# A change to a kernel

A Trainium2 kernel in raw Bass. Each change is traced through the code before it is run; then its result is given, and at the end why.

## The inputs

The reference program's inputs, by name, type and shape:

~~~text
x: float32 [6250, 256]
src: int32 [200000]
dst: int32 [200000]
edge_weight: float32 [200000]
L0_gnn_weight: float32 [256, 256]
L0_gnn_bias: float32 [256]
L0_mix_Wq: float32 [256, 256]
L0_mix_bq: float32 [256]
L0_mix_Wk: float32 [256, 256]
L0_mix_bk: float32 [256]
L0_mix_Wv: float32 [256, 256]
L0_mix_bv: float32 [256]
L0_mix_Wo: float32 [256, 256]
L0_mix_bo: float32 [256]
L0_mix_W1: float32 [256, 1024]
L0_mix_b1: float32 [1024]
L0_mix_W2: float32 [1024, 256]
L0_mix_b2: float32 [256]
L0_mix_ln1_g: float32 [256]
L0_mix_ln1_b: float32 [256]
L0_mix_ln2_g: float32 [256]
L0_mix_ln2_b: float32 [256]
L0_ffn_gamma: float32 [256]
L0_ffn_beta: float32 [256]
L0_ffn_Wr: float32 [256, 8]
L0_ffn_br: float32 [8]
L0_ffn_W1: float32 [8, 256, 512]
L0_ffn_b1: float32 [8, 512]
L0_ffn_W2: float32 [8, 512, 256]
L0_ffn_b2: float32 [8, 256]
~~~

## The kernel

This version passes the check below. Parts that the changes do not touch are left out, as marked.

~~~python
import concourse.bass as bass
from concourse import mybir
from contextlib import ExitStack
F32 = mybir.dt.float32
BF16 = mybir.dt.bfloat16
F16 = mybir.dt.float16
F32R = mybir.dt.float32r
I32 = mybir.dt.int32
I16 = mybir.dt.int16
U32 = mybir.dt.uint32
ALU = mybir.AluOpType
ACT = mybir.ActivationFunctionType
AX = mybir.AxisListType.X
ds = bass.ds
P = 128
N = 6250
NE = 200000
D = 256
# ... lines 19 to 23 left out
E = 8
H = 512
HC = H // P
EPS = 1e-5
NB = -(-N // P)
LASTN = N - (NB - 1) * P
GB = 4
FULL = NB // GB
assert NB == FULL * GB + 1
EDGE_COLS = NE // P
TAILE = NE - P * EDGE_COLS
JT = 7
CH = 8
STREAMS = 2
BATCH = JT * CH
NQ = -(-(EDGE_COLS + 1) // BATCH)
ECP = NQ * BATCH
PAIRS = NQ // 2
# ... lines 42 to 52 stand in the diff
MROWS = NB + DUP
assert MROWS == 56
ROOM = STREAMS * (RUN - 1)
HALF = 8
UNITS = HALF // 2
NG = (NE + NB * (ROOM + P - 1)) // P
STEPS_G = -(-NG // HALF)
NG = STEPS_G * HALF
ROWS = 4
HOTS = 3
AHEAD_HOT = HOTS - 1
AHEAD_LOW = AHEAD_HOT + 1
WIN = 8
NWIN = -(-STEPS_G // WIN)
NPART = 4
WT = WIN * HALF
FIRST = 2 * HALF
NSLOT = NG * P
# ... lines 71 to 76 left out
assert KP * RUN <= DUMP
# ... lines 78 to 104 left out
def wait(eng, sem, value, passed=None):
# ... lines 106 to 109 left out
class Chain:
    def __init__(self, eng, sem, passed=None):
        self.eng, self.sem, self.base, self.off, self.k, self.passed = eng, sem, 0, 0, 0, passed
    def __call__(self, ins, apart=False):
        self.k += 1
        ins.then_inc(self.sem, 1)
        (wait_apart if apart else wait)(self.eng, self.sem, self.off + (self.base + self.k), self.passed)
# ... lines 117 to 147 left out
WHOLE = float(1 << 23)
def program(nc, x, src, dst, edge_weight, gnn_w, gnn_b, Wq, bq, Wk, bk, Wv, bv, Wo, bo,
# ... lines 150 to 156 left out
    with ctx:
        def sem(name):
            return ctx.enter_context(nc.semaphore(name))
        def alloc(stack, name, shape, dt=F32):
            return stack.enter_context(nc.sbuf_tensor(name, shape, dt))
# ... lines 162 to 184 left out
        stats = alloc(early, "stats", [P, GB, 6])
        gmv = alloc(early, "gmv", [P, GB, 2])
        grs = alloc(early, "grs", [P, GB])
        fmv = alloc(early, "fmv", [P, GB, 2])
        frs = alloc(early, "frs", [P, GB])
        gspan = alloc(early, "gspan", [P, 2, NB])
        gcol = alloc(early, "gcol", [P, 1])
        sorting = ExitStack()
        tri_bf = alloc(sorting, "tri_bf", [P, P], BF16)
        ones_bf = alloc(sorting, "ones_bf", [P, P], BF16)
        ident_h = alloc(sorting, "ident_h", [P, P], F16)
        digit_h = alloc(sorting, "digit_h", [P, P], F16)
        iota_b = alloc(sorting, "iota_b", [P, NB, CH], BF16)
        iota_k = alloc(sorting, "iota_k", [P, KP, CH], BF16)
        iota_r = alloc(sorting, "iota_r", [P, RUN, CH], BF16)
        before = alloc(sorting, "before", [P, JT, JT, CH], BF16)
        fresh = alloc(sorting, "fresh", [P, CH, NB + 1])
        k16 = alloc(sorting, "k16", [P, 2])
        zeros = alloc(sorting, "zeros", [P, ZEROS], BF16)
        bkt = alloc(sorting, "bkt", [P, ECP], BF16)
        fields = alloc(sorting, "fields", [P, NQ * JT, NF, CH], BF16)
        raw = ExitStack()
        ea = alloc(raw, "ea", [P, ECP])
# ... lines 208 to 221 stand in the diff
        gint = alloc(sorting, "gint", [P, NB], I32)
        runs = alloc(sorting, "runs", [P, STREAMS, NB + 1])
        runs_i = alloc(sorting, "runs_i", [P, 3, STREAMS, NB + 1], I32)
        runs_h = alloc(sorting, "runs_h", [P, 2, STREAMS, NB + 1], F16)
        nrun = alloc(sorting, "nrun", [P, CH, NB + 1], F32)
        first = alloc(sorting, "first", [P, CH, NB + 1])
        shift = alloc(sorting, "shift", [P, CH, NB + 1])
        reach = alloc(sorting, "reach", [P, CH, NB + 1])
        top_shift = alloc(sorting, "top_shift", [P, CH])
        rank = alloc(sorting, "rank", [P, NB, CH], F16)
        pos_i = alloc(sorting, "pos_i", [P, BATCH], I32)
        low_i = alloc(sorting, "low_i", [P, BATCH], I32)
        low_b = alloc(sorting, "low_b", [P, BATCH], BF16)
        high_b = alloc(sorting, "high_b", [P, BATCH], BF16)
        xin = alloc(sorting, "xin", [P, GB, D])
        xn1 = alloc(sorting, "xn1", [P, GB, D])
        xnT1 = alloc(sorting, "xnT1", [P, KC, GB * P])
        shift1 = alloc(sorting, "shift1", [P, GB])
        sup_sb = alloc(sorting, "sup_sb", [P, GB, D])
        tally = alloc(sorting, "tally", [P, NQ * CH, NB], F16)
        flags = alloc(sorting, "flags", [P, KEPT, JT * NB * CH], BF16)
        blank = alloc(sorting, "blank", [P, ZW0 // RECW, RECW], BF16)
        sorting.close()
        dest_i = alloc(early, "dest_i", [P, NG], I32)
        raws = [alloc(early, f"raws{a}", [P, WT, RECW], BF16) for a in range(2)]
        t_bits = alloc(early, "t_bits", [P, 3, WT], I32)
        t_dst = [alloc(early, f"t_dst{a}", [P, WT], I32) for a in range(2)]
# ... lines 249 to 255 left out
        apart = alloc(early, "apart", [P, 432 - E * HC])
# ... lines 257 to 281 left out
        tok_all = alloc(late, "tok_all", [P, NB], I32)
# ... lines 283 to 302 left out
        pos_r = [alloc(late, f"pos_r{r}", [P, TOPK, GB], I32) for r in range(ZB)]
        tail_f = alloc(late, "tail_f", [P, E])
        tail_i = alloc(late, "tail_i", [P, E], I32)
        filled_i = alloc(late, "filled_i", [P, E], I32)
# ... lines 307 to 314 left out
        expert_i = alloc(late, "expert_i", [P, NPAIR], I32)
        row_i = alloc(late, "row_i", [P, NPAIR], I32)
        b1_sel = [alloc(late, f"b1_sel{q}", [P, HC]) for q in range(2)]
        y_w = [alloc(late, f"y_w{q}", [P, 2, D]) for q in range(2)]
        zt = [alloc(late, f"zt{r}", [P, 2, ZW]) for r in range(RING)]
        zt_t = [alloc(late, f"zt_t{q}", [P, KC, PT]) for q in range(2)]
        h_t = [alloc(late, f"h_t{q}", [P, HC, PT]) for q in range(2)]
        w1_sel = [alloc(late, f"w1_sel{q}", [P, KC * H]) for q in range(2)]
        b2_b = alloc(late, "b2_b", [P, E, D])
        below = alloc(late, "below", [P, 435])
        w_all = alloc(late, "w_all", [P, E, 2, HC * D])
        y = [work[:, k, :].rearrange("p (t d) -> p t d", d=D) for k in range(3)]
        xb = [work[:, 3 + k, :].rearrange("p (t d) -> p t d", d=D) for k in range(2)]
        late.close()
        edges_in = sem("edges_in")
        x_in = sem("x_in")
        mixw_in = sem("mixw_in")
        slots_zero = sem("slots_zero")
        consts = sem("consts")
        pool_seq = sem("pool_seq")
# ... lines 335 to 341 stand in the diff
        dst_done = sem("dst_done")
        z_ready = sem("z_ready")
        oh_done = sem("oh_done")
        oh_read = sem("oh_read")
        tot_done = sem("tot_done")
        gspan_done = sem("gspan_done")
        gcol_done = sem("gcol_done")
        idx_done = sem("idx_done")
        t1v_done = sem("t1v_done")
        op_done = sem("op_done")
        sorted_ = sem("sorted")
        rec_done = sem("rec_done")
        var_done = sem("var_done")
        std_done = sem("std_done")
        xn_done = sem("xn_done")
        tr_done = sem("tr_done")
        trc_done = sem("trc_done")
# ... lines 359 to 456 left out
        SCAT_ALL = NQ * CH // STREAMS * 16
        STORES = 16 * (FULL + 1)
        EARLY = (3, 4, 6, 7)
        LATER = (5, 0, 1, 2)
        def flagged(q, k, kept):
            if kept:
                return flags[:, ds(q, 1), :].rearrange("p a (j b c) -> p (a j) b c", b=NB, c=CH)
            return onehot[k][:, :, :, :]
        def converted(s):
            return 1 if s * HALF < FIRST else s // WIN + 2
        def blocks(g):
            return GB if g < FULL else 1
        def stores_before(g, k):
            return 16 * len(range(k, g + 1, 3))
        def sends_before(g, k):
            return sum(16 * TOPK * blocks(n) for n in range(k, g + 1, ZB))
        def needed(k):
            return k + LEAD - 2 if k < STEPS else FULL
        block = ctx.enter_context(nc.Block())
        @block.sync
# ... lines 477 to 486 stand in the diff
                else:
                    sp.dma_start(to[0:LASTN, 0, :], x[FULL * GB * P:N, :]).then_inc(done, 16)
            load_x(xin, 0, GB, x_in)
            for w, a in ((wg_sb[:, :, :], gnn_w), (wkv_sb[:, :, 0:D], Wk), (wkv_sb[:, :, D:2 * D], Wv),
                         (wq_sb[:, :, :], Wq), (wo_sb[:, :, :], Wo), (w1_sb[:, :, :], W1), (w2_sb[:, :, :], W2)):
                sp.dma_start(w, a.rearrange("(c p) n -> p c n", p=P)).then_inc(mixw_in, 16)
            for n, a in enumerate((bo, b2, ln1_g, ln1_b, ln2_g, ln2_b, gnn_b)):
                sp.dma_start(row_b[:, n, :], a.partition_broadcast(P)).then_inc(mixw_in, 16)
            sp.dma_start(bkv_b[:, 0:D], bk.partition_broadcast(P)).then_inc(mixw_in, 16)
            sp.dma_start(bkv_b[:, D:2 * D], bv.partition_broadcast(P)).then_inc(mixw_in, 16)
            with nc.allow_non_contiguous_dma(reason="bias columns, a few kilobytes"):
                sp.dma_start(bq_col[:, :], bq.rearrange("(c p) -> p c", p=P)).then_inc(mixw_in, 16)
                sp.dma_start(b1_col[:, :], b1.rearrange("(c p) -> p c", p=P)).then_inc(mixw_in, 16)
            with sp.Fori(1, FULL) as g:
                sp.wait_ge(xn_done, g)
                load_x(xin, g, GB, x_in)
            sp.wait_ge(xn_done, FULL)
            load_x(xin, FULL, 1, x_in)
            sp.wait_ge(op_done, KEPT)
            sp.wait_ge(oh_read, NQ + KEPT)
# ... lines 507 to 527 left out
            def load_rows(to, a, g, done):
                row = g * (GB * P)
                sp.dma_start(to[:, 0:blocks(g), :], a[row:row + blocks(g) * P, :].rearrange("(t p) d -> p t d", p=P)).then_inc(done, 16)
# ... lines 531 to 633 left out
        def _(pool):
# ... lines 635 to 638 left out
            seq(pool.memset(digit_h[:, :], float(DIGIT)))
            seq(pool.memset(ones[:, :], 1.0))
            seq(pool.memset(blank[:, :, :], 0.0))
            pool.iota(blank[:, :, :].rearrange("p t c -> p (t c)").bitcast(I16).rearrange("p (t c) -> p t c", c=RECW)[:, :, RECW - 1],
# ... lines 643 to 651 left out
            pool.iota(k16[:, 0:1], [[0, 1]], base=0, channel_multiplier=1, allow_small_or_imprecise_dtypes=True)
            pool.iota(iota_b[:, :, :], [[1, NB], [0, CH]], base=0, channel_multiplier=0,
                      allow_small_or_imprecise_dtypes=True).then_inc(consts, 1)
            pool.affine_select(out=ident[:, :], in_=ones[:, :], compare_op=ALU.is_equal, fill=0.0, base=0,
                               pattern=[[-1, P]], channel_multiplier=1)
            pool.iota(iota_k[:, :, :], [[RUN, KP], [0, CH]], base=0, channel_multiplier=0, allow_small_or_imprecise_dtypes=True)
            pool.iota(iota_r[:, :, :], [[1, RUN], [0, CH]], base=0, channel_multiplier=0, allow_small_or_imprecise_dtypes=True)
            pool.memset(before[:, :, :, :], 0.0)
            seq(pool.memset(fresh[:, :, :], 1.0))
            for j in range(1, JT):
                pool.memset(before[:, j, 0:j, :], 1.0)
            pool.memset(fresh[:, :, 0:1], 0.0)
            pool.memset(nrun[:, :, 0:1], 0.0)
            for s in range(STREAMS):
                pool.memset(runs[:, s, NB:NB + 1], float(NSLOT + s * DUMP))
            bv3 = blockones[:, :].rearrange("p (h d) -> p h d", d=DH)
            seq(pool.affine_select(out=bv3, in_=ones[:, :].rearrange("p (h d) -> p h d", d=DH), compare_op=ALU.is_ge,
# ... lines 669 to 674 stand in the diff
                for c in range(CH):
                    s = c % STREAMS
                    if c % (CH // 2) == 0:
                        wait_apart(pool, rec_done, q * 2 + (c // (CH // 2) + 1), pool_passed)
                    if c >= STREAMS or not (isinstance(q, int) and q == 0):
                        wait_apart(pool, scattered[s], q * (16 * CH // STREAMS) + 16 * (c // STREAMS), pool_passed)
                    pool.indirect_dma_start(
                        out=slots, out_offset=bass.IndirectOffsetOnAxis(ap=st_pos[k][0:KP, c:c + 1], axis=0),
                        in_=rec[k][0:KP, c, :, :].rearrange("p r f -> p (r f)"), in_offset=None).then_inc(scattered[s], 16)
            def pair(i, nb, nxt, kept):
                for k in range(2):
                    scatter(i * 2 + k, k)
            over_sort(pool, None, 0, pair)
            for s in range(STREAMS):
                pool.wait_ge(scattered[s], SCAT_ALL)
            pool.wait_ge(sup_stored, STORES)
            pool.memset(nought[:, :], 0.0)
# ... lines 692 to 708 left out
            for t in range(2):
                pool.iota(empty[:, t, TOK:TOK + 1].bitcast(I32), [[0, 1]], base=NB * P + t, channel_multiplier=2)
# ... lines 711 to 728 left out
            def add_pair(i):
# ... lines 730 to 737 left out
                for t in range(2):
                    pool.indirect_dma_start(
                        out=out, out_offset=bass.IndirectOffsetOnAxis(ap=zt[i % RING][:, t, TOK:TOK + 1].bitcast(I32), axis=0),
# ... lines 741 to 760 left out
        def _(pe):
# ... lines 762 to 771 left out
            def add_counts(i, kept):
                for k in range(2):
                    pe.wait_ge(oh_done, i * 2 + (k + 1))
                    for j in range(JT):
                        last = pe.matmul(ps[k][:, 0:NB * CH], lhsT=ones_bf[:, :], rhs=flat(i * 2 + k, k, j, kept),
                                         start=(j == 0), stop=(j == JT - 1))
# ... lines 778 to 783 left out
            sum_tally(NQ - 1)
# ... lines 785 to 788 left out
            def transposes(nb, source, banks, done):
                for c in range(KC):
                    for j in range(nb):
                        last = pe.transpose(ps[banks[c]][:, j * P:(j + 1) * P], source[:, j, c * P:(c + 1) * P], ident[:, :])
                last.then_inc(done, 1)
# ... lines 794 to 811 left out
            def ranks(q, k, kept):
# ... lines 813 to 817 left out
                if not kept:
                    pe.wait_ge(oh_done, q + (NQ + 1 - KEPT))
                for j in range(JT):
                    last = pe.matmul(ps[1][:, 0:NB * CH], lhsT=tri_bf[:, :], rhs=flat(q, k, j, kept), start=(j == 0), stop=(j == JT - 1))
                last.then_inc(oh_read, 1)
            def sort(q, k, halves=(0, 1)):
                if 0 in halves:
                    pe.wait_ge(op_done, q + 1)
                for c in range(halves[0] * (CH // 2), halves[-1] * (CH // 2) + CH // 2):
                    half, o = c // (CH // 2), c % (CH // 2) * (RUN * NF)
                    if o == 0 and not (isinstance(q, int) and q == 0):
                        pe.wait_ge(rec_done, q * 2 + (half - 1))
                    for j in range(JT):
                        last = pe.matmul(ps[2 + half][:, o:o + RUN * NF], lhsT=piece[:, j, :, c], rhs=spread[:, j, :, :, c],
                                         start=(j == 0), stop=(j == JT - 1))
# ... lines 833 to 1063 left out
                    e = up(i)
                if i + 1 < NPAIR:
                    tz(i + 1)
                if j == 2 and n <= FULL:
                    routes(n, blocks(n))
                if i:
                    down(i - 1, before_e)
                if j == 1 and n <= FULL:
                    turned(n, blocks(n))
                if j == 3 and n <= FULL:
                    ranked(n, blocks(n))
                before_e = e
        @block.scalar
        def _(act):
            act.wait_ge(z_ready, 2)
            for k in range(ZERO_DMAS):
                act.dma_start(slots[0:NSLOT, :].rearrange("(p a t) c -> a p (t c)", p=P, a=ZERO_DMAS)[k, :, :],
                              blank[:, :, :].rearrange("p t c -> p (t c)")).then_inc(slots_zero, 16)
# ... lines 1082 to 1094 stand in the diff
                act.wait_ge(wait, n + 1)
                for c in range(KC):
                    last = act.activation(to[:, c, 0:T], ps[banks[c]][:, 0:T], ACT.Copy)
                last.then_inc(done, 1)
            def pack(q, k):
                for half in range(2):
                    act.wait_ge(sorted_, q * 2 + (half + 1))
                    if half == 0 and not (isinstance(q, int) and q < 2):
                        for s in range(STREAMS):
                            act.wait_ge(scattered[s], q * (16 * CH // STREAMS) - 16 * CH // STREAMS)
                    act.activation(rec[k][0:KP, half * (CH // 2):(half + 1) * (CH // 2), :, :],
                                   ps[2 + half][0:KP, 0:CH // 2 * RUN * NF].rearrange("p (c r f) -> p c r f", r=RUN, f=NF),
                                   ACT.Copy).then_inc(rec_done, 1)
            def count(q):
                if not (isinstance(q, int) and q == 0):
                    act.wait_ge(t1v_done, q)
                act.activation(nrun[:, :, 1:NB + 1], tally[:, ds(q * CH, CH), :], ACT.Copy,
                               bias=(RUN - 1) / (2.0 * RUN), scale=1.0 / RUN).then_inc(parted, 1)
# ... lines 1113 to 1123 left out
            def deviate(i, nb):
                act.wait_ge(var_done, i + 1)
                act.activation(frs[:, 0:nb], fmv[:, 0:nb, 1], ACT.Sqrt, bias=eps_col[:, 0:1]).then_inc(std_done, 1)
            def normalise(i, nb):
# ... lines 1128 to 1130 left out
                for j in range(nb):
                    last = act.activation(xn1[:, j, :], xin[:, j, :], ACT.Identity, bias=shift1[:, j:j + 1], scale=frs[:, j:j + 1])
                last.then_inc(xn_done, 1)
            def pair(i, nb, nxt, kept):
                if not (isinstance(i, int) and i == 0):
                    pack(i * 2 - 1, 1)
                count(i * 2 + 1)
                if nb > 1:
                    take(i, 1, nb)
                    take(i, 2, nb)
                    take(i, 3, nb)
                if nxt:
                    deviate(i + 1, nxt)
                pack(i * 2, 0)
                if nxt:
                    normalise(i + 1, nxt)
                if nb or nxt:
                    count(i * 2 + 2)
# ... lines 1149 to 1156 stand in the diff
            over_sort(act, None, 0, pair)
            pack(NQ - 1, 1)
            def weigh_edges(s):
                a, h, o = s // WIN % 2, s % 2, s % HOTS
                act.wait_ge(is_low_done, s + 1)
                act.wait_ge(conv_done, converted(s))
                if s >= HOTS:
                    act.wait_ge(summed, (s - HOTS + 1) * UNITS)
                for k in range(HALF):
                    col = s % WIN * HALF + k
                    last = act.activation(hot[o][:, k, :], is_low[h][:, :, k], ACT.Copy, scale=t_w[a][:, col:col + 1])
                last.then_inc(hot_done, 1)
            def keys(b):
                if b >= 2:
                    act.wait_ge(acc_done, b - 1)
                act.wait_ge(kraw_done, b + 1)
                act.activation(vaug[:, b % 2, :, 0:P], ps[6][:, D:2 * D].rearrange("p (c e) -> p c e", c=KC), ACT.Copy).then_inc(v_read, 1)
# ... lines 1174 to 1178 left out
            for s in range(STEPS_G):
# ... lines 1180 to 1185 left out
                for g in range(FULL + 1):
# ... lines 1187 to 1203 left out
                    if l == 14:
                        act.wait_ge(var2_done, g + 1)
                        act.activation(frs[:, 0:nb], fmv[:, 0:nb, 1], ACT.Sqrt, bias=eps_col[:, 0:1]).then_inc(std2_done, 1)
# ... lines 1207 to 1259 left out
            z_turned(0)
            for i in range(NPAIR):
                k, j, n = i // STEP, i % STEP, i // STEP + LEAD
                if i + 1 < NPAIR:
                    take_up(i + 1)
                gelu(i)
                if i + 1 < NPAIR:
                    z_turned(i + 1)
                if i == 0:
                    deviation(LEAD)
                if j == 1 and n <= FULL:
                    turned(n)
                if j == 3 and n <= FULL:
                    odds(n)
                if j == 2 and n < FULL:
                    deviation(n + 1)
        @block.vector
# ... lines 1277 to 1302 stand in the diff
                    dve.wait_ge(oh_read, n - 1)
                dve.tensor_tensor(out=flagged(q, k, kept),
# ... lines 1305 to 1311 stand in the diff
            seq(dve.tensor_tensor(out=gcount[:, :], in0=tot[:, 0, :], in1=tot[:, 1, :], op=ALU.add))
            seq(dve.tensor_scalar(out=gint[:, :], in0=gcount[:, :], scalar1=float(ROOM + P - 1), scalar2=None, op0=ALU.add))
            seq(dve.tensor_scalar(out=gint[:, :], in0=gint[:, :], scalar1=P.bit_length() - 1, scalar2=None, op0=ALU.logical_shift_right))
            seq(dve.tensor_copy(out=gcount[:, :], in_=gint[:, :]))
            seq(dve.tensor_tensor_scan(out=gspan[:, 0, :], data0=ones[:, 0:NB], data1=gcount[:, :], initial=0.0,
                                       op0=ALU.mult, op1=ALU.add))
            dve.tensor_tensor(out=gspan[:, 1, :], in0=gspan[:, 0, :], in1=gcount[:, :], op=ALU.subtract).then_inc(gspan_done, 1)
            dve.wait_ge(gspan_done, 1)
            dve.wait_ge(consts, 2)
            seq(dve.tensor_scalar(out=runs[:, 0, 0:NB], in0=gspan[:, 1, :], scalar1=float(P), scalar2=None, op0=ALU.mult))
            seq(dve.scalar_tensor_tensor(out=runs[:, 1, 0:NB], in0=tot[:, 0, :], scalar=float(RUN - 1), in1=runs[:, 0, 0:NB],
                                         op0=ALU.add, op1=ALU.add))
            seq(dve.tensor_copy(out=runs_i[:, 0, :, :], in_=runs[:, :, :]))
            dve.tensor_scalar(out=runs_i[:, 1, :, :], in0=runs_i[:, 0, :, :], scalar1=DIGIT - 1, scalar2=None, op0=ALU.bitwise_and)
            seq(dve.tensor_scalar(out=runs_i[:, 2, :, :], in0=runs_i[:, 0, :, :], scalar1=DIGIT.bit_length() - 1, scalar2=None,
                                  op0=ALU.logical_shift_right))
            dve.tensor_copy(out=runs_h[:, :, :, :], in_=runs_i[:, 1:3, :, :]).then_inc(starts_done, 1)
            dve.wait_ge(gcol_done, 1)
# ... lines 1330 to 1332 left out
            def locate(q):
                dve.wait_ge(counted, q + 1)
                seq(dve.tensor_tensor_scan(out=first[:, :, :].rearrange("p c b -> p (c b)"),
                                           data0=fresh[:, :, :].rearrange("p c b -> p (c b)"),
                                           data1=nrun[:, :, :].bitcast(I16).rearrange("p c (b h) -> p (c b) h", h=2)[:, :, 0],
                                           initial=0.0, op0=ALU.mult, op1=ALU.add))
                dve.wait_ge(runs_done, q + 1)
                seq(dve.scalar_tensor_tensor(out=shift[:, :, :], in0=first[:, :, :], scalar=-float(RUN),
                                             in1=ps[0][:, 0:CH * (NB + 1)].rearrange("p (c b) -> p c b", b=NB + 1),
                                             op0=ALU.mult, op1=ALU.add))
                seq(dve.scalar_tensor_tensor(out=reach[:, :, :], in0=first[:, :, :], scalar=k16[:, 0:1], in1=shift[:, :, :],
                                             op0=ALU.is_le, op1=ALU.mult))
# ... lines 1345 to 1351 left out
            def position(q, k, kept):
                b3 = bkt[:, ds(q * BATCH, BATCH)].rearrange("p (j c) -> p j c", c=CH)
                dve.tensor_tensor(out=same[:, :, :, :], in0=b3[:, :, None, :].to_broadcast([P, JT, JT, CH]),
                                  in1=b3[:, None, :, :].to_broadcast([P, JT, JT, CH]), op=ALU.is_equal)
                dve.wait_ge(oh_read, q + (NQ + 1))
                dve.scalar_tensor_tensor(out=rank[:, :, :], in0=first[:, :, 0:NB].rearrange("p c b -> p b c"), scalar=float(RUN),
                                         in1=ps[1][:, 0:NB * CH].rearrange("p (b c) -> p b c", c=CH),
                                         op0=ALU.mult, op1=ALU.add).then_inc(t1v_done, 1)
                dve.wait_ge(t1v_done, q + 1)
                seq(dve.tensor_tensor(out=marks[:, :, 0:NB, :], in0=flagged(q, k, kept),
                                      in1=rank[:, None, :, :].to_broadcast([P, JT, NB, CH]), op=ALU.mult))
                seq(dve.tensor_tensor(out=marks[:, :, NB:MROWS, :], in0=same[:, :, :, :], in1=before[:, :, :, :], op=ALU.mult))
                for w in (28, 14, 7):
                    seq(dve.tensor_tensor(out=marks[:, :, 0:w, :], in0=marks[:, :, 0:w, :], in1=marks[:, :, w:2 * w, :], op=ALU.add))
                with nc.allow_low_precision(reason="whole numbers below 2048"):
                    seq(dve.tensor_reduce(out=pos_i[:, :].rearrange("p (j c) -> p j c", c=CH),
                                          in_=marks[:, :, 0:7, :].rearrange("p j b c -> p j c b"), axis=AX, op=ALU.add))
                seq(dve.tensor_scalar(out=low_i[:, :], in0=pos_i[:, :], scalar1=RUN - 1, scalar2=None, op0=ALU.bitwise_and))
                dve.tensor_tensor(out=high_b[:, :], in0=pos_i[:, :], in1=low_i[:, :], op=ALU.subtract)
                seq(dve.tensor_copy(out=low_b[:, :], in_=low_i[:, :]))
            def spread_out(q, k):
                if not (isinstance(q, int) and q == 0):
                    dve.wait_ge(sorted_, q * 2)
                low3, high3 = [a[:, :].rearrange("p (j c) -> p j c", c=CH)[:, :, None, :] for a in (low_b, high_b)]
                seq(dve.tensor_tensor(out=place[:, :, :, :], in0=low3.to_broadcast([P, JT, RUN, CH]),
                                      in1=iota_r[:, None, :, :].to_broadcast([P, JT, RUN, CH]), op=ALU.is_equal))
                dve.tensor_tensor(out=piece[:, :, 0:KP, :], in0=high3.to_broadcast([P, JT, KP, CH]),
                                  in1=iota_k[:, None, :, :].to_broadcast([P, JT, KP, CH]), op=ALU.is_equal)
                dve.tensor_tensor(out=spread[:, :, :, :, :].rearrange("p j r f c -> p (j r) f c"),
# ... lines 1381 to 1393 stand in the diff
                dve.tensor_copy(out=mv[:, ds(i * GB, nb), :], in_=fmv[:, 0:nb, :])
                dve.tensor_copy(out=rstd[:, ds(i * GB, nb)], in_=frs[:, 0:nb])
                dve.scalar_tensor_tensor(out=shift1[:, 0:nb], in0=fmv[:, 0:nb, 0], scalar=-1.0, in1=frs[:, 0:nb],
                                         op0=ALU.mult, op1=ALU.mult).then_inc(scale_done, 1)
            def pair(i, nb, nxt, kept):
                if not kept:
                    flag(i * 2 + 1, 1, i * 2 + (NQ + 1))
                locate(i * 2)
                position(i * 2, 0, kept)
                spread_out(i * 2, 0)
                name_places(i * 2, 0)
                if nxt:
                    dve.wait_ge(x_in, i * 16 + 32)
                    moments(xin, nxt, fmv, var_done)
                if (nb or nxt) and kept < 2:
                    flag(i * 2 + 2, 0, i * 2 + (NQ + 2))
                locate(i * 2 + 1)
                if nxt:
                    normalise(i + 1, nxt)
                position(i * 2 + 1, 1, kept)
# ... lines 1414 to 1424 stand in the diff
                dve.wait_ge(kvacc_done, 1)
                for c in range(KC):
                    o = c * (P + 4)
                    seq(dve.tensor_copy(out=ksum[:, c:c + 1], in_=ps[7][:, o + P:o + P + 1]))
                    seq(dve.scalar_tensor_tensor(out=kvbd[:, c, :], in0=bkv_b[:, D + c * P:D + (c + 1) * P], scalar=ksum[:, c:c + 1],
                                                 in1=ps[7][:, o:o + P], op0=ALU.mult, op1=ALU.add))
                    dve.tensor_tensor(out=kvbd[:, c, :], in0=kvbd[:, c, :], in1=blockones[:, :], op=ALU.mult)
                for c in range(KC):
                    last = dve.tensor_scalar(out=ksel[:, c, :], in0=blockones[:, :], scalar1=ksum[:, c:c + 1], scalar2=None, op0=ALU.mult)
                last.then_inc(kvbd_done, 1)
            def wide(row, nb):
                return row_b[:, row:row + 1, :].to_broadcast([P, nb, D])
            def convert(w, lo=0, hi=WT):
                a, n = w % 2, min(hi, NG - w * WT)
                words = raws[a][:, :, :].rearrange("p t c -> p (t c)").bitcast(I32).rearrange("p (t c) -> p t c", c=2)
                w_word, word = words[:, lo:n, 0], words[:, lo:n, 1]
                bits = [t_bits[:, k, lo:n] for k in range(3)]
                weight = t_w[a][:, lo:n].bitcast(I32)
# ... lines 1443 to 1448 left out
                dve.tensor_scalar(out=t_dst[a][:, lo:n], in0=word, scalar1=16, scalar2=0x1FFF, op0=ALU.logical_shift_right,
                                  op1=ALU.bitwise_and).then_inc(dst_done, 1)
                dve.tensor_scalar(out=bits[0], in0=word, scalar1=P - 1, scalar2=None, op0=ALU.bitwise_and)
                dve.tensor_scalar(out=bits[1], in0=word, scalar1=6, scalar2=0x6000, op0=ALU.logical_shift_left, op1=ALU.bitwise_and)
                dve.tensor_scalar(out=bits[2], in0=word, scalar1=9, scalar2=29, op0=ALU.logical_shift_right, op1=ALU.logical_shift_left)
                seq(dve.tensor_scalar(out=weight, in0=w_word, scalar1=LOW_BITS, scalar2=None, op0=ALU.bitwise_and))
                dve.tensor_copy(out=t_low[a][:, lo:n], in_=bits[0])
                seq(dve.tensor_tensor(out=weight, in0=weight, in1=bits[1], op=ALU.bitwise_or))
                seq(dve.tensor_tensor(out=weight, in0=weight, in1=bits[2], op=ALU.bitwise_or))
# ... lines 1458 to 1478 left out
            def widen_keys(g):
# ... lines 1480 to 1482 left out
                for j in range(blocks(g)):
                    b = g * GB + j
                    last = dve.tensor_scalar(out=xn[:, j, :], in0=xa[:, j, :], scalar1=mv[:, b, 0:1], scalar2=rstd[:, b:b + 1],
                                             op0=ALU.subtract, op1=ALU.mult)
# ... lines 1487 to 1496 left out
            def widen(n, nb):
# ... lines 1498 to 1500 left out
                for j in range(nb):
                    b = n * GB + j
                    last = dve.tensor_scalar(out=xn[:, j, :], in0=xa[:, j, :], scalar1=mv[:, b, 0:1], scalar2=rstd[:, b:b + 1],
                                             op0=ALU.subtract, op1=ALU.mult)
# ... lines 1505 to 1522 left out
            def weigh_heads(n, nb, step):
# ... lines 1524 to 1530 left out
                else:
                    seq(dve.reciprocal(out=attnT[:, 1, 0:T], in_=attnT[:, 1, 0:T]))
                    for hh in range(KC):
                        last = dve.tensor_tensor(out=attnT[:, hh, 0:T], in0=ps[6 + hh][:, 0:T], in1=attnT[:, hh, 0:T], op=ALU.mult)
# ... lines 1535 to 1541 left out
            def layer_norm(n, nb, t, m, r, std_ready, rows_gb, to):
                dve.wait_ge(std_ready, n + 1)
                seq(dve.reciprocal(out=r[:, 0:nb], in_=r[:, 0:nb]))
                for j in range(nb):
                    last = dve.scalar_tensor_tensor(out=t[:, j, :], in0=t[:, j, :], scalar=m[:, j, 0:1], in1=row_b[:, rows_gb[0], :],
                                                    op0=ALU.subtract, op1=ALU.mult)
                seq(last)
                for j in range(nb):
                    last = dve.scalar_tensor_tensor(out=to[:, j, :], in0=t[:, j, :], scalar=r[:, j:j + 1], in1=row_b[:, rows_gb[1], :],
                                                    op0=ALU.mult, op1=ALU.add)
                return last
            def finish(g, nb):
                seq(layer_norm(g, nb, fin, fmv, frs, std2_done, (4, 5), fin))
# ... lines 1555 to 1576 left out
            for s in range(STEPS_G):
# ... lines 1578 to 1589 left out
                for g in range(FULL + 1):
# ... lines 1591 to 1596 left out
                    if l == 14:
                        dve.wait_ge(fin_read, g + 1)
                        moments(fin, nb, fmv, var2_done)
# ... lines 1600 to 1609 left out
                    if l == 6:
                        dve.wait_ge(wo_done, g + 1)
                        seq(add_halves(nb, tmp, xn, 4))
                        moments(tmp, nb, gmv, var1_done)
# ... lines 1614 to 1626 left out
            def spread_of(g):
                k, nb = g % 3, blocks(g)
                wait_apart(dve, v_done, g + 1, dve_passed)
                for j in range(nb):
                    last = dve.bn_stats(out=lstats[:, j, :], in_=y[k][:, j, :])
                seq(last, apart=True)
                for j in range(nb):
                    last = dve.bn_aggr(out=lmv[:, g % 2, j, :], in_=lstats[:, j, :])
                seq(last)
                dve.tensor_scalar(out=lrs[:, g % 2, 0:nb], in0=lmv[:, g % 2, 0:nb, 1], scalar1=1.0 + EPS, scalar2=EPS * EPS,
                                  op0=ALU.mult, op1=ALU.add).then_inc(var_t, 1)
            def norm(g):
# ... lines 1639 to 1644 left out
                for j in range(nb):
                    last = dve.scalar_tensor_tensor(out=z[:, j, 0:D], in0=y[g % 3][:, j, :], scalar=lmv[:, k, j, 0:1],
                                                    in1=lrow_b[:, 0, :], op0=ALU.subtract, op1=ALU.mult)
                seq(last)
                for j in range(nb):
                    last = dve.scalar_tensor_tensor(out=z[:, j, 0:D], in0=z[:, j, 0:D], scalar=lrs[:, k, j:j + 1],
                                                    in1=lrow_b[:, 1, :], op0=ALU.mult, op1=ALU.add)
                last.then_inc(z_done, 1)
            def prefer(n):
                nb = blocks(n)
                dve.wait_ge(logit_done, n + 1)
                seq(dve.tensor_tensor(out=logit[:, 0:nb, :], in0=ps[6][:, 0:nb * E].rearrange("p (t e) -> p t e", e=E),
                                      in1=br_b[:, None, :].to_broadcast([P, nb, E]), op=ALU.add), apart=True)
                for j in range(nb):
                    last = dve.max(out=top[:, j, :], in_=logit[:, j, :])
                seq(last, apart=True)
# ... lines 1661 to 1673 left out
            def weigh_shares(n):
# ... lines 1675 to 1678 left out
                seq(dve.tensor_tensor(out=gw[:, 0:nb, 3], in0=gw[:, 0:nb, 1], in1=gw[:, 0:nb, 2], op=ALU.mult))
                for m in range(TOPK):
                    last = dve.tensor_tensor(out=share[:, m, 0:nb, :], in0=chosen[:, m, 0:nb, :],
                                             in1=gw[:, 0:nb, 2 + m:3 + m].to_broadcast([P, nb, E]), op=ALU.mult)
                seq(last)
                dve.tensor_tensor(out=z[:, 0:nb, D:D + E], in0=share[:, 0, 0:nb, :], in1=share[:, 1, 0:nb, :], op=ALU.add)
                dve.tensor_copy(out=z[:, 0:nb, TOK].bitcast(I32), in_=tok_all[:, n * GB:n * GB + nb])
            def settle(n):
# ... lines 1687 to 1693 left out
                for m in range(TOPK):
                    last = dve.tensor_tensor(out=pick[:, m, 0:nb, :], in0=chosen[:, m, 0:nb, :], in1=rowpos[:, 0:nb, :], op=ALU.mult)
# ... lines 1696 to 1698 left out
            def list_pairs(first, last):
                n, partial = last - first, last == NPAIR
                seq(dve.tensor_tensor(out=filled_i[:, :], in0=run[:, 0, :], in1=first_row[:, :], op=ALU.subtract))
                if partial:
                    seq(dve.tensor_scalar(out=filled_i[:, :], in0=filled_i[:, :], scalar1=float(PT - 1), scalar2=None, op0=ALU.add))
                seq(dve.tensor_scalar(out=filled_i[:, :], in0=filled_i[:, :], scalar1=PT.bit_length() - 1, scalar2=None,
                                      op0=ALU.logical_shift_right))
                seq(dve.tensor_tensor_scan(out=ends[:, :], data0=ones[:, 0:E], data1=filled_i[:, :], initial=0.0, op0=ALU.mult, op1=ALU.add))
                seq(dve.tensor_tensor(out=ends[:, :], in0=ends[:, :], in1=taken[:, :], op=ALU.subtract))
                dve.scalar_tensor_tensor(out=taken[:, :], in0=ends[:, :], scalar=float(STEP), in1=taken[:, :], op0=ALU.min, op1=ALU.add)
                seq(dve.tensor_tensor(out=start[:, :], in0=filled_i[:, :], in1=ends[:, :], op=ALU.subtract))
                seq(dve.scalar_tensor_tensor(out=start[:, :], in0=start[:, :], scalar=float(PT), in1=first_row[:, :], op0=ALU.mult, op1=ALU.add))
# ... lines 1711 to 1714 left out
                seq(dve.tensor_tensor(out=past[:, 0:n, :], in0=past[:, 0:n, :], in1=leap[:, None, :].to_broadcast([P, n, E]), op=ALU.mult))
# ... lines 1716 to 1718 left out
                dve.tensor_scalar(out=row_i[:, first:last], in0=hops[:, 0:n], scalar1=float(E * CAP), scalar2=None, op0=ALU.min)
                dve.tensor_scalar(out=expert_i[:, first:last], in0=count_e[:, 0:n], scalar1=float(E - 1), scalar2=None,
# ... lines 1721 to 1727 left out
            dve.tensor_scalar(out=step_row[:, :], in0=iota_row[:, 0:NPAIR - LAST], scalar1=float(PT), scalar2=None, op0=ALU.mult)
            dve.memset(taken[:, :], 0.0)
            dve.memset(leap[:, E - 1:E], float(E * CAP))
# ... lines 1731 to 1768 left out
            def weigh(i, e):
# ... lines 1770 to 1775 left out
                for t in range(2):
                    last = dve.tensor_scalar(out=y_w[q][:, t, :], in0=y_w[q][:, t, :], scalar1=zt[i % RING][:, t, D:D + E][:, ds(e, 1)],
                                             scalar2=None, op0=ALU.mult)
# ... lines 1779 to 1809 left out
_NAMES = ["x", "src", "dst", "edge_weight", "L0_gnn_weight", "L0_gnn_bias", "L0_mix_Wq", "L0_mix_bq", "L0_mix_Wk",
# ... lines 1811 to 1827 left out
~~~

## The check

Each version is built for the chip and then run in the instruction-level simulator with its race detector on. The run must end, and the outputs must be finite and agree with the reference within bounds. A version can fail by a data race, a semaphore race, a deadlock, NaN or inf, wrong values, a read of memory that it has not written, or a refusal by the build. The simulator fills memory that was never written with NaN and refuses most reads of bytes that still belong to an earlier tile. The race detector takes semaphore waits and drains, with what follows from them, as order. Queue order serves between TensorE's matmuls and transposes, except in the row-tile case below; on another engine it does not order a compute instruction's write after an earlier compute instruction's read, whatever the distance. It also counts as data races, when nothing orders them, two engines on one PSUM bank and 32-partition quadrant, reads included; two matmuls from different row tiles of one tiling mode into one bank and quadrant; and two Pool instructions in which different Q7 cores both read or both write the same 16 partitions, the cores being counted from each operand's start partition. A wait on an engine's compute instruction covers its earlier compute instructions. Most reads of SBUF or PSUM bytes last written under another tensor's name are refused, padding included.

## Change 1, to the kernel above

~~~diff
--- before.py
+++ after.py
@@ -42,11 +42,13 @@
 assert NQ == 2 * PAIRS and PAIRS == FULL + 2
 NOWHERE = 60 * P
 KEPT = 10
+SPLIT_FROM = NQ - 3 * 4 - 2
 RUN = 16
 KP = 104
 NF = 4
 RECW = NF
 MARK = 0x20002000
+MARK_HALF = MARK >> 16
 LOW_BITS = 0x1FFF9FFF
 assert (JT * P + NB * (RUN - 1)) // RUN <= KP
 DUP = JT
@@ -208,14 +210,15 @@
         eb = alloc(raw, "eb", [P, ECP])
         ec = alloc(raw, "ec", [P, ECP])
         ed = alloc(raw, "ed", [P, ECP])
+        ee = alloc(raw, "ee", [P, ECP])
         raw.close()
         marks = alloc(sorting, "marks", [P, JT, MROWS, CH], F16)
         piece = alloc(sorting, "piece", [P, JT, P, CH], BF16)
         spread = alloc(sorting, "spread", [P, JT, RUN, NF, CH], BF16)
-        onehot = [alloc(sorting, f"onehot{k}", [P, JT, NB, CH], BF16) for k in range(2)]
         place = alloc(sorting, "place", [P, JT, RUN, CH], BF16)
         same = alloc(sorting, "same", [P, JT, JT, CH], BF16)
         rec = [alloc(sorting, f"rec{k}", [P, CH, RUN, RECW], BF16) for k in range(2)]
+        onehot = [alloc(sorting, f"onehot{k}", [P, JT, NB, CH], BF16) for k in range(2)]
         st_pos = [alloc(sorting, f"st_pos{k}", [P, CH], I32) for k in range(2)]
         tot = alloc(sorting, "tot", [P, STREAMS, NB])
         gcount = alloc(sorting, "gcount", [P, NB])
@@ -335,7 +338,7 @@
         dve_seq = sem("dve_seq")
         pool_passed = sem("pool_passed")
         dve_passed = sem("dve_passed")
-        sp_passed = sem("sp_passed")
+        src_in = sem("src_in")
         e_ready = sem("e_ready")
         words_done = sem("words_done")
         fields_done = sem("fields_done")
@@ -477,10 +480,11 @@
         def _(sp):
             split = P * EDGE_COLS
             sp.wait_ge(e_ready, 1)
-            for buf, a in ((eb[:, :].bitcast(I32), src), (ea[:, :].bitcast(I32), dst), (ec[:, :], edge_weight)):
-                sp.dma_start(buf[:, 0:EDGE_COLS], a[0:split].rearrange("(p j) -> p j", p=P)).then_inc(edges_in, 16)
+            for buf, a, done in ((eb[:, :].bitcast(I32), src, src_in), (ea[:, :].bitcast(I32), dst, edges_in),
+                                 (ec[:, :], edge_weight, edges_in)):
+                sp.dma_start(buf[:, 0:EDGE_COLS], a[0:split].rearrange("(p j) -> p j", p=P)).then_inc(done, 16)
                 with nc.allow_non_contiguous_dma(reason="the edges left over, one a partition"):
-                    sp.dma_start(buf[0:TAILE, EDGE_COLS:EDGE_COLS + 1], a[split:NE].rearrange("(p j) -> p j", j=1)).then_inc(edges_in, 16)
+                    sp.dma_start(buf[0:TAILE, EDGE_COLS:EDGE_COLS + 1], a[split:NE].rearrange("(p j) -> p j", j=1)).then_inc(done, 16)
             def load_x(to, g, nb, done):
                 if nb == GB:
                     sp.dma_start(to[:, :, :], x[ds(g * (GB * P), GB * P), :].rearrange("(t p) d -> p t d", p=P)).then_inc(done, 16)
@@ -669,6 +673,22 @@
                                    fill=0.0, base=0, pattern=[[-DH, P // DH], [0, DH]], channel_multiplier=1))
             pool.affine_select(out=bv3, in_=bv3, compare_op=ALU.is_ge, fill=0.0, base=DH - 1,
                                pattern=[[DH, P // DH], [0, DH]], channel_multiplier=-1).then_inc(consts, 1)
+            srci, dsti, shifted, parts = [e[:, :].bitcast(I32) for e in (eb, ea, ed, ee)]
+            dst_halves = ea[:, :].bitcast(I16).rearrange("p (j h) -> p h j", h=2)
+            pool.wait_ge(src_in, 16 * 2)
+            pool.wait_ge(dve_seq, 2)
+            seq(pool.tensor_scalar(out=shifted, in0=shifted, scalar1=-float(P), scalar2=float(MARK_HALF), op0=ALU.mult, op1=ALU.add))
+            pool.tensor_tensor(out=shifted, in0=shifted, in1=srci, op=ALU.add).then_inc(words_done, 1)
+            pool.wait_ge(edges_in, 16 * 4)
+            seq(pool.tensor_scalar(out=dst_halves[:, 1, :], in0=dsti, scalar1=float(MARK_HALF), scalar2=None, op0=ALU.add))
+            pool.wait_ge(words_done, 2)
+            seq(pool.tensor_tensor(out=shifted, in0=shifted, in1=parts, op=ALU.add))
+            seq(pool.tensor_tensor(out=shifted, in0=shifted, in1=srci, op=ALU.add))
+            seq(pool.tensor_copy(out=dst_halves[:, 0, :], in_=shifted))
+            seq(pool.memset(ec[TAILE:P, EDGE_COLS:EDGE_COLS + 1], 0.0))
+            seq(pool.memset(ec[:, EDGE_COLS + 1:ECP], 0.0))
+            seq(pool.memset(ea[TAILE:P, EDGE_COLS:EDGE_COLS + 1], 0.0))
+            pool.memset(ea[:, EDGE_COLS + 1:ECP], 0.0).then_inc(words_done, 1)
             pool.wait_ge(slots_zero, 16 * ZERO_DMAS)
             def scatter(q, k):
                 wait_apart(pool, idx_done, q + 1, pool_passed)
@@ -1082,13 +1102,14 @@
             def split_fields(f):
                 halves = (ec, ea)[f // 2][:, :].bitcast(BF16).rearrange("p (n c h) -> p h n c", c=CH, h=2)
                 act.activation(fields[:, :, f, :], halves[:, f % 2, :, :], ACT.Copy).then_inc(fields_done, 1)
-            act.wait_ge(words_done, 1)
             for q in range(NQ):
                 act.wait_ge(oh_read, q + 1)
                 act.activation(tally[:, q * CH:(q + 1) * CH, :], ps[q % 2][:, 0:NB * CH].rearrange("p (b c) -> p c b", c=CH),
                                ACT.Copy).then_inc(tallied, 1)
-                if q % 4 == 2 and q // 4 < NF:
-                    split_fields(q // 4)
+                if q == SPLIT_FROM:
+                    act.wait_ge(words_done, 3)
+                if q >= SPLIT_FROM and (q - SPLIT_FROM) % 3 == 0 and (q - SPLIT_FROM) // 3 < NF:
+                    split_fields((q - SPLIT_FROM) // 3)
             act.wait_ge(tallied, NQ)
             def copy_transposed(n, nb, banks, wait, to, done):
                 T = nb * P
@@ -1149,8 +1170,8 @@
                 if nxt:
                     copy_transposed(i + 1, nxt, (4, 7), tr_done, xnT1, trc_done)
                     take(i + 1, 0, nxt)
+            deviate(0, GB)
             count(0)
-            deviate(0, GB)
             normalise(0, GB)
             copy_transposed(0, GB, (4, 7), tr_done, xnT1, trc_done)
             take(0, 0, GB)
@@ -1277,26 +1298,20 @@
         def _(dve):
             seq = Chain(dve, dve_seq, dve_passed)
             srci, dsti, shifted = [e[:, :].bitcast(I32) for e in (eb, ea, ed)]
+            def moments(source, nb, m, done):
+                for j in range(nb):
+                    last = dve.bn_stats(out=stats[:, j, :], in_=source[:, j, :])
+                seq(last, apart=True)
+                for j in range(nb):
+                    last = dve.bn_aggr(out=m[:, j, :], in_=stats[:, j, :])
+                last.then_inc(done, 1)
             dve.memset(srci[:, EDGE_COLS:ECP], NOWHERE)
             dve.memset(dsti[:, EDGE_COLS:ECP], 0)
             dve.memset(ec[:, EDGE_COLS:ECP], 0.0).then_inc(e_ready, 1)
             dve.memset(eps_col[:, :], EPS)
-            dve.wait_ge(edges_in, 16 * 6)
-            weight = ec[:, :].bitcast(I32)
+            dve.wait_ge(src_in, 16 * 2)
             seq(dve.tensor_scalar(out=shifted, in0=srci, scalar1=7, scalar2=None, op0=ALU.logical_shift_right))
             seq(dve.tensor_copy(out=bkt[:, :], in_=shifted))
-            dve.tensor_scalar(out=srci, in0=srci, scalar1=P - 1, scalar2=None, op0=ALU.bitwise_and)
-            dve.tensor_scalar(out=dsti, in0=dsti, scalar1=16, scalar2=MARK, op0=ALU.logical_shift_left, op1=ALU.bitwise_or)
-            seq(dve.tensor_scalar(out=shifted, in0=weight, scalar1=6, scalar2=0x180, op0=ALU.logical_shift_right, op1=ALU.bitwise_and))
-            seq(dve.tensor_tensor(out=dsti, in0=dsti, in1=srci, op=ALU.bitwise_or))
-            dve.tensor_scalar(out=srci, in0=weight, scalar1=20, scalar2=0xE00, op0=ALU.logical_shift_right, op1=ALU.bitwise_and)
-            seq(dve.tensor_tensor(out=dsti, in0=dsti, in1=shifted, op=ALU.bitwise_or))
-            seq(dve.tensor_tensor(out=dsti, in0=dsti, in1=srci, op=ALU.bitwise_or))
-            seq(dve.tensor_scalar(out=weight, in0=weight, scalar1=LOW_BITS, scalar2=MARK, op0=ALU.bitwise_and, op1=ALU.bitwise_or))
-            for word in (ec, ea):
-                dve.memset(word[TAILE:P, EDGE_COLS:EDGE_COLS + 1], 0.0)
-                last = dve.memset(word[:, EDGE_COLS + 1:ECP], 0.0)
-            last.then_inc(words_done, 1)
             dve.wait_ge(consts, 1)
             def flag(q, k, n, kept=False):
                 if not kept:
@@ -1305,7 +1320,19 @@
                                   in0=bkt[:, ds(q * BATCH, BATCH)].rearrange("p (j c) -> p j c", c=CH)[:, :, None, :].to_broadcast([P, JT, NB, CH]),
                                   in1=iota_b[:, None, :, :].to_broadcast([P, JT, NB, CH]), op=ALU.is_equal).then_inc(oh_done, 1)
             over_turns(dve, None, 0, KEPT // 2, 0, lambda i: [flag(i * 2 + k, k, i * 2 + k, True) for k in range(2)])
+            dve.wait_ge(edges_in, 16 * 4)
+            dve.wait_ge(words_done, 1)
+            weight = ec[:, :].bitcast(I32)
+            dve.tensor_scalar(out=ee[:, :].bitcast(I32), in0=weight, scalar1=6, scalar2=0x180, op0=ALU.logical_shift_right,
+                              op1=ALU.bitwise_and)
+            dve.tensor_scalar(out=srci, in0=weight, scalar1=20, scalar2=0xE00, op0=ALU.logical_shift_right, op1=ALU.bitwise_and)
+            dve.tensor_scalar(out=weight, in0=weight, scalar1=LOW_BITS, scalar2=MARK, op0=ALU.bitwise_and,
+                              op1=ALU.bitwise_or).then_inc(words_done, 1)
             over_turns(dve, None, KEPT // 2, PAIRS, 0, lambda i: [flag(i * 2 + k, k, i * 2 + k) for k in range(2)])
+            dve.wait_ge(x_in, 16)
+            moments(xin, GB, fmv, var_done)
+            dve.wait_ge(fields_done, NF)
+            seq(dve.memset(piece[:, :, KP:P, :], 0.0))
             dve.wait_ge(tot_done, 1)
             seq(dve.tensor_reduce(out=tot[:, :, :], in_=ps[7][:, 0:NB * CH].rearrange("p (i s b) -> p s b i", i=CH // STREAMS, s=STREAMS),
                                   axis=AX, op=ALU.add))
@@ -1381,13 +1408,6 @@
                                   in0=place[:, :, :, :].rearrange("p j r c -> p (j r) c")[:, :, None, :].to_broadcast([P, JT * RUN, NF, CH]),
                                   in1=fields[:, ds(q * JT, JT), :, :].rearrange("p j f c -> p j (f c)")[:, :, None, :].to_broadcast([P, JT, RUN, NF * CH]),
                                   op=ALU.mult).then_inc(op_done, 1)
-            def moments(source, nb, m, done):
-                for j in range(nb):
-                    last = dve.bn_stats(out=stats[:, j, :], in_=source[:, j, :])
-                seq(last, apart=True)
-                for j in range(nb):
-                    last = dve.bn_aggr(out=m[:, j, :], in_=stats[:, j, :])
-                last.then_inc(done, 1)
             def normalise(i, nb):
                 dve.wait_ge(std_done, i + 1)
                 seq(dve.reciprocal(out=frs[:, 0:nb], in_=frs[:, 0:nb]))
@@ -1414,11 +1434,7 @@
                 spread_out(i * 2 + 1, 1)
                 name_places(i * 2 + 1, 1)
             dve.wait_ge(mixw_in, 16 * MIXW_DMAS)
-            dve.wait_ge(x_in, 16)
-            moments(xin, GB, fmv, var_done)
             normalise(0, GB)
-            dve.wait_ge(fields_done, NF)
-            seq(dve.memset(piece[:, :, KP:P, :], 0.0))
             dve.wait_ge(tallied, NQ)
             over_sort(dve, seq, SORT_SEQ, pair)
             def close_keys():
~~~

### Trace

1. The diff, hunk by hunk.
 - Constants: `SPLIT_FROM`, `MARK_HALF`.
 - Allocation: a fifth raw buffer `ee`; `onehot` moves behind `rec`.
 - Semaphores: `sp_passed` becomes `src_in`.
 - SP: the two `src` DMAs signal `src_in`, the other four `edges_in`.
 - Pool: builds the record words in `ed` and `ea`, clears tails of `ec` and `ea`, uses `words_done`.
 - ScalarE: `words_done` wait moves into the tally loop; `split_fields` turns are renumbered; `deviate(0)` precedes `count(0)`.
 - VectorE: `moments` moves up; word building shrinks to three instructions on `ee`, `srci`, `weight`; first moments and the `piece` memset move before `tot_done`.

2. Sizes. `EDGE_COLS` = 1562, `TAILE` = 64, `NQ` = 28, `ECP` = 1568, `SPLIT_FROM` = 28 - 12 - 2 = 14. The splits fall at q = 14, 17, 20, 23, so four fields, and `fields_done` reaches `NF` = 4. That count agrees.

3. Does the move of `onehot` keep it clear of the raw buffers? Each raw buffer takes 1568 × 4 = 6272 bytes, five take 31360. From the same base: `marks` 6272, `piece` 14336 (to 20608), `spread` 7168 (to 27776), `place` 1792 (to 29568), `same` 784 (to 30352), `rec` 2 × 1024 (to about 32400). `onehot` therefore starts past 31360, which is needed because `flag` with n ≥ 10 writes it while Pool may still read `ee`. The tensors that do overlap `ee` (`spread`, `place`, `same`, `rec0`) are written in the sort, behind `dve.wait_ge(fields_done, NF)`, which follows ScalarE's `words_done` 3, which follows all of Pool's reads. The overlap is ordered.

4. DMA semaphores. `src_in` receives 2 × 16 = 32, awaited as `16 * 2`; `edges_in` 4 × 16 = 64, awaited as `16 * 4`. Both waits ask for the full sum, so no partial completion meets them. The pads are memset before `e_ready`, on which SP waits.

5. Pool's first two instructions. VectorE's `shifted = src >> 7` and the copy to `bkt` are the first two `seq` instructions, so `pool.wait_ge(dve_seq, 2)` covers the write and the read of `ed`. Pool then forms -128·(src>>7) + 0x2000 and, after a `seq` wait, adds `srci`: (src & 127) + 0x2000. Pads hold 7680, whose low seven bits are 0. The values are small enough for fp32 arithmetic.

6. Does Pool's add read `srci` before VectorE overwrites it? The add increments `words_done` to 1 and VectorE waits for 1 before its new block. VectorE's third instruction raises it to 2, Pool waits for 2, and Pool's last memset raises it to 3. Increments alternate behind waits, so each wait has one possible meaning.

7. Values. The high half becomes dst + 0x2000, at most 14441, which fits int16. The in-place instruction reads word j and writes only bytes 4j+2 and 4j+3 of that word. The low half is 0x2000 + up to 0x7F + up to 0x180 + up to 0xE00, at most 0x2FFF, with disjoint bits, so the adds equal the former ORs. Pool's dependent writes are separated by `seq`, and the tail memsets follow as well. The words match the earlier formula.

8. VectorE's new block, three neighbours in a row:
 `dve.tensor_scalar(out=ee[:, :].bitcast(I32), in0=weight, ...)`
 `dve.tensor_scalar(out=srci, in0=weight, ...)`
 `dve.tensor_scalar(out=weight, in0=weight, ...).then_inc(words_done, 1)`
 The first two read all 6272 bytes per partition of `ec`; the third writes the same bytes. Neither of the first two carries `seq` or any `then_inc`, and no wait stands before the third. Is there an order from the readers to the writer?

9. The `words_done` 1 and `edges_in` 64 waits precede all three instructions, so they give nothing between them. The third's increment comes after its own write. The check's rule says that outside TensorE queue order does not order a write after an earlier read. The Trainium skill's Vector engine page likewise denies that the drain between Vector instructions is a data-visibility fence; it states that for read after write, while the rule of the check settles the write after read here.

10. Did the removed block have the same gap? There the two reads of `weight` were `seq(... out=shifted, in0=weight ...)` and `out=srci, in0=weight`, followed by `seq(dve.tensor_tensor(out=dsti, ...))` twice before `weight` was written. Those waits covered both reads. They went out with the OR instructions now on Pool, and nothing replaced them. The question of step 8 stays open against the new code: two unordered read/write pairs on `ec`.

11. Could a cycle stop the run earlier? Pool needs VectorE's three words instructions, which follow the ten kept flags and Pool's first increment. ScalarE holds at q = 14 until `words_done` 3, which does not depend on ScalarE's later tallies. VectorE's `x_in` 16 comes from SP's first `load_x`, with no wait ahead but `e_ready`. The moved `deviate(0, GB)` gets `var_done` from moments placed before `tot_done`. No cycle shows.

12. The `piece` memset at rows `KP:P` overlays `eb`, `ec` and part of `ed`; `fields_done` 4 implies that ScalarE has read `ec` and, through `words_done` 3, that Pool is finished. It is closed.

13. Forecast: arithmetic, counts and overlays hold. The write of `weight` after two unawaited reads on VectorE has no ordering on any schedule, and it comes early in the run. A data race is expected first.

Verdict before the run: it fails with a data race (chance of passing: 8 in 100).

### Result

The version passed the check. It also gave the right result on a Trainium2 chip.

## Why change 1 passed

A near version failed with a data race:

~~~text
RaceCondition: Serialization hazard (Pool instruction with Q7 core 0 writing SBUF partitions 64-79 then Pool instruction with Q7 core 4 writing SBUF partitions 64-79): the earlier instruction is Pool instruction #43 and engine Pool is only synchronized with Pool instructions through #42 when the current instruction issues; two Q7 cores both reading, or both writing, the same 16 SBUF partitions at the same time can corrupt data and hang the Pool engine (seen on trn2 hardware). Make the Pool engine wait for the earlier instruction's completion before it issues the current one.
Earlier instruction:
[cut]
~~~

From that version to this one:

~~~diff
--- before.py
+++ after.py
@@ -686,8 +686,8 @@
             seq(pool.tensor_tensor(out=shifted, in0=shifted, in1=srci, op=ALU.add))
             seq(pool.tensor_copy(out=dst_halves[:, 0, :], in_=shifted))
-            for word in (ec, ea):
-                pool.memset(word[TAILE:P, EDGE_COLS:EDGE_COLS + 1], 0.0)
-                last = pool.memset(word[:, EDGE_COLS + 1:ECP], 0.0)
-            last.then_inc(words_done, 1)
+            seq(pool.memset(ec[TAILE:P, EDGE_COLS:EDGE_COLS + 1], 0.0))
+            seq(pool.memset(ec[:, EDGE_COLS + 1:ECP], 0.0))
+            seq(pool.memset(ea[TAILE:P, EDGE_COLS:EDGE_COLS + 1], 0.0))
+            pool.memset(ea[:, EDGE_COLS + 1:ECP], 0.0).then_inc(words_done, 1)
             pool.wait_ge(slots_zero, 16 * ZERO_DMAS)
             def scatter(q, k):
~~~

The easiest place to break is the tail clearing that moved from VectorE, which has no Q7 cores, to Pool. By the check's rule, cores are counted from each operand's start partition. `ec[TAILE:P, ...]` starts at partition 64, so core 0 writes 64-79; `ec[:, EDGE_COLS + 1:ECP]` starts at 0, so core 4 writes 64-79. The columns differ, but the partitions do not.

The near version issued these memsets in a loop with no wait between them. Its message names that shape: core 0 on 64-79, then core 4 on 64-79, with Pool synchronised only through #42. The pair is likely the two `ec` memsets, after the waited `seq(pool.tensor_copy(out=dst_halves[:, 0, :], ...))`. Here `seq(...)` around the first three memsets makes Pool wait for each before the next. The `ea` pair has the same shape and the same wait.

The removed VectorE block had the same memsets unwaited, and the core rule did not apply there.

Elsewhere, the alternating `words_done` 1, 2, 3 orders the handovers between engines, and `fields_done` guards reuse of the raw bytes.

One point stays unexplained: two unawaited VectorE reads of `weight` precede its in-place write. The printed rule does not order them, yet the run reported nothing and the chip result was right. The printed text does not say why.

The trace in hindsight. Steps 8 to 10 and 13 produced the wrong forecast. The code facts are right: no wait stands between the two reads and `dve.tensor_scalar(out=weight, in0=weight, ...)`. Step 13 went too far with a near-certain race. That applied the check's sentence literally; the run did not report this pair. Nothing printed clearly shows the exception, so the pass does not establish a general ordering rule. Step 9's skill-page support concerned read after write, as it admitted, and gave the finding no extra weight.

The checkable omission is step 7: "the tail memsets follow as well". It looked at data dependence only. It never asked which Q7 cores write partitions 64-79 when one memset starts at `TAILE` = 64 and the next at 0. The check states that rule, and the `seq(...)` wrappers answer it.

The sizes, semaphore totals and field values recount correctly.

To carry over. When instructions move from VectorE to Pool, compare the start partitions of neighbouring operands: if they differ and the ranges overlap, look for a completion wait between them, even when the columns are disjoint.
